# A change to a kernel

A Trainium2 kernel in raw Bass. Each change is traced through the code before it is run; then its result is given, and at the end why.

## The inputs

The reference program's inputs, by name, type and shape:

~~~text
x: float32 [32, 32, 512]
ctx_1024: float32 [32, 257, 512]
L0_xattn_Wq: float32 [512, 512]
L0_xattn_bq: float32 [512]
L0_xattn_Wk: float32 [512, 512]
L0_xattn_bk: float32 [512]
L0_xattn_Wv: float32 [512, 512]
L0_xattn_bv: float32 [512]
L0_xattn_Wo: float32 [512, 512]
L0_xattn_bo: float32 [512]
L0_xattn_raw_thresholds: float32 [16, 1, 1]
L0_attn_Wq: float32 [2, 8, 512, 64]
L0_attn_Wk: float32 [2, 8, 512, 64]
L0_attn_Wv: float32 [2, 8, 512, 64]
L0_attn_Wg: float32 [2, 512, 512]
L0_attn_Wo: float32 [2, 512, 512]
L0_attn_gn_scale: float32 [2, 512]
L0_attn_gn_bias: float32 [2, 512]
L0_attn_ln1_scale: float32 [2, 512]
L0_attn_ln1_bias: float32 [2, 512]
L0_attn_ln2_scale: float32 [2, 512]
L0_attn_ln2_bias: float32 [2, 512]
L0_attn_ffn_w1: float32 [2, 512, 2048]
L0_attn_ffn_w2: float32 [2, 2048, 512]
L0_ffn_router_w: float32 [8, 512]
L0_ffn_w_gate: float32 [8, 1024, 512]
L0_ffn_w_up: float32 [8, 1024, 512]
L0_ffn_w_down: float32 [8, 512, 1024]
~~~

## The kernel

This version passes the check below. Parts that the changes do not touch are left out, as marked.

~~~python
from contextlib import ExitStack
import numpy as np
import concourse.bass as bass
from concourse import mybir
F32 = mybir.dt.float32
F32R = mybir.dt.float32r
I32 = mybir.dt.int32
U32 = mybir.dt.uint32
ALU = mybir.AluOpType
ACT = mybir.ActivationFunctionType
AX = mybir.AxisListType
P = 128
D = 512
DC = D // P
NB, S = 32, 32
TOK = NB * S
NT = TOK // P
BPT = P // S
SK = 257
SKE = SK + 1
CTX_ROW = 3 * P
# ... lines 22 to 33 left out
R_BANK = (2, 2, 2, 2, 2, 0, 1, 2)
# ... lines 35 to 47 left out
VEC = {"bq": 0, "bk": 4, "bv": 8, "thr": 12, "head": 16}
# ... lines 49 to 53 left out
    eng.wait_ge(semaphore, 1)
    eng.wait_ge(semaphore, value)
def to_line(nc, holder, name):
    gap = (LINE_AT + -nc.sbuf_base // 32 * 32) % LINE
    if gap:
        holder(name, [P, gap // 4])
# ... lines 60 to 66 stand in the diff
        last = nc.tensor.matmul(out, lhs(t, a), rhs(t, b), start=start and n == 0, stop=n == len(steps) - 1)
    return last
class Ahead:
    def __init__(self, nc, at):
        def sb(name, shape, dt=F32):
            return nc.alloc_sbuf_tensor_at(name, shape, dt, offset=self.at[name])
# ... lines 73 to 97 left out
def build(nc, a, out, dbg=None):
    with ExitStack() as whole:
# ... lines 100 to 104 left out
        def sem(name):
            taken.append(nc.alloc_semaphore(name))
            return taken[-1]
# ... lines 108 to 112 left out
        bank = [whole.enter_context(nc.psum_tensor(f"bank{i}", [P, 512], F32)) for i in range(8)]
# ... lines 114 to 121 left out
        ident = keep("ident", [P, P])
        ahead = Ahead(nc, nc.sbuf_base)
        A = ahead.A
        cross_attention(nc, a, whole, holder, sem, bank, X, ident, vec, mhalf, x1_stats, ahead)
        end_phase()
        keep("under_A", [P, NT, D])
        if dbg != "x1":
            route = Route(nc, keep, m_mv, m_veps)
            experts = Experts()
            mixture(nc, a, out, whole, holder, sem, bank, X, A, ident, mhalf, route, experts, X_AT)
            retention_layers(nc, a, whole, holder, sem, bank, X, A, ident, vec, mhalf, x1_stats, route, ahead, experts)
            return
        if dbg == "x1":
            done = sem("dbg_done")
# ... lines 136 to 141 left out
def cross_attention(nc, a, whole, holder, sem, bank, X, ident, vec, mhalf, x1_stats, ahead):
    def col(name, c=0):
        return vec[:, VEC[name] + c:VEC[name] + c + 1]
    with ExitStack() as phase:
# ... lines 146 to 148 left out
        vlast = sb("vlast", [P, DC, NB])
# ... lines 150 to 160 left out
        ctx = [sb("ctx0", [P, 2, DC, CTX_ROW], F32R)]
        ctxraw = [sb(f"ctxraw{i}", [P, DC, SK]) for i in range(2)]
        pT = sb("pT", [P, 2, DC, P])
# ... lines 164 to 170 left out
        craw = sb("craw", [P, DC, NB])
# ... lines 172 to 181 left out
        with ExitStack() as inner:
# ... lines 183 to 185 left out
            ctx.append(sbi("ctx1", [P, 2, DC, CTX_ROW], F32R))
# ... lines 187 to 190 left out
            kT = sbi("kT", [P, DC, SK])
# ... lines 192 to 196 left out
            nb = sbi("nb", [P, DC])
            floor = sbi("floor", [P, DC])
            psums = sbi("psums", [P, DC])
            rsum = sbi("rsum", [P, DC])
            ctx_in = [sem("ctx_in0"), sem("ctx_in1")]
            ctx_hi, ctx_lo, zeroed = sem("ctx_hi"), sem("ctx_lo"), sem("zeroed")
# ... lines 203 to 209 stand in the diff
            vl_ps, vl_ok = sem("vl_ps"), sem("vl_ok")
            th_act, th_dve = sem("th_act"), sem("th_dve")
            weights = [(a["xwq"], wq), (a["xwv"], wv), (a["xwk"], wk), (a["xwo"], wo)]
            T_BANK = (0, 1, 5, 6)
            A, xn0 = ahead.A, ahead.xn0
            ahead_w = [(w, half) for w in (ahead.wq, ahead.wk, ahead.wv) for half in range(2)]
            names = "ag ve rs a0 st xh turned xf xn_hi xn_lo w_hi w_lo q_ps k_ps".split()
            e = {n: sem("a_" + n) for n in names}
            ahead_in = [sem(f"a_in{i}") for i in range(WS)]
            tables_in = sem("a_tables")
            k_ps, v_ps, s_ps, p_turned, pv_ps, o_ps = (sem(n) for n in ("k_ps", "v_ps", "s_ps", "p_turned", "pv_ps", "o_ps"))
            k_ok, v_ok = (sem(n) for n in ("k_ok", "v_ok"))
            u_ok, soft_ok, ex_ok, pr_ok, rsum_ok, pn_ok, plast_ok = (
                sem(n) for n in ("u_ok", "soft_ok", "ex_ok", "pr_ok", "rsum_ok", "pn_ok", "plast_ok"))
            pT_ok, spread_ps, olast_ok, oT_ok, oT_biased, oT_hi, oT_lo, x1_sum, x1_ok = (
                sem(n) for n in ("pT_ok", "spread_ps", "olast_ok", "oT_ok", "oT_biased", "oT_hi", "oT_lo", "x1_sum", "x1_ok"))
            qb_ok, x1_measured = sem("qb_ok"), sem("x1_measured")
            ctx_view = a["ctx"]
            with nc.Block() as block:
                @block.sync
                def _(sp):
                    def load(it, k):
                        b = BPT * it + k
                        sp.dma_start(ctxraw[k % 2][:, :, :], ctx_view[bass.ds(b, 1), :, :].rearrange("o p (c n) -> p (o c) n", c=DC)).then_inc(ctx_in[k % 2], 16)
# ... lines 234 to 236 left out
                    sp.dma_start(ident[:, :], a["ident"]).then_inc(id_in, 16)
# ... lines 238 to 245 left out
                    sp.dma_start(ctxraw[0][:, :, :], a["ctx"][0].rearrange("p (c n) -> p c n", c=DC)).then_inc(ctx_in[0], 16)
# ... lines 247 to 255 left out
                    for k in range(2, BPT):
                        sp.wait_ge(ctx_hi, k - 1)
                        sp.wait_ge(ctx_lo, k - 1)
                        load(0, k)
                    with sp.Fori(1, NT - 1) as it:
                        for k in range(BPT):
                            sp.wait_ge(ctx_hi, BPT * it + k - 1)
                            sp.wait_ge(ctx_lo, BPT * it + k - 1)
# ... lines 264 to 266 left out
                    for k in range(BPT):
                        sp.wait_ge(ctx_hi, BPT * (NT - 1) + k - 1)
                        sp.wait_ge(ctx_lo, BPT * (NT - 1) + k - 1)
                        load(NT - 1, k)
                        ahead_load(k)
                    sp.wait_ge(v_ps, 2 * NB)
# ... lines 273 to 277 left out
                        sp.wait_ge(e["w_hi"], j - WS + 1)
                        sp.wait_ge(e["w_lo"], j - WS + 1)
                        ahead_load(j)
                    for i in range(WS):
                        sp.wait_ge(ahead_in[i], 32)
                    sp.wait_ge(tables_in, 64)
# ... lines 284 to 289 stand in the diff
                        pool.wait_ge(veps_ok, i + 1)
                        cols = slice(2 * i, 2 * i + 2) if i < 2 else slice(4, 8)
                        nc.gpsimd.tensor_tensor(rstd[:, cols], veps[:, cols], mhalf[:, 0:cols.stop - cols.start], ALU.pow).then_inc(rstd_ok, 1)
                    def context_lo(it, k, b):
                        pool.wait_ge(ctx_hi, b + 1)
                        nc.gpsimd.tensor_tensor(ctx[k % 2][:, 1, :, 0:SK], ctxraw[k % 2][:, :, :], r(ctx[k % 2][:, 0, :, 0:SK]),
# ... lines 296 to 299 left out
                    def normalise(b):
                        pool.wait_ge(rsum_ok, b + 1)
                        nc.gpsimd.tensor_tensor(pr[:, :, 0:SK], pr[:, :, 0:SK], rsum[:, :].unsqueeze(2).broadcast_to([P, DC, SK]),
                                                ALU.mult).then_inc(pn_ok, 1)
                        pool.wait_ge(pn_ok, b + 1)
                        nc.gpsimd.tensor_tensor(plast[:, :, :], pr[:, :, SK - 1:SK].broadcast_to([P, HPC, XD]),
                                                ones[:, :].unsqueeze(1).broadcast_to([P, HPC, XD]), ALU.mult).then_inc(plast_ok, 1)
                    def body(it, first, last):
                        for k in range(BPT):
                            b = BPT * it + k
                            if not (first and k == 0):
                                pool.wait_ge(s_ps, b)
                            else:
                                pool.wait_ge(q_ok, 2 * DC)
                                nc.gpsimd.memset(r(ctx[1][:, :, :, SK:SKE]), 0.0).then_inc(zeroed, 1)
                            own_queries(b)
                            if not (last and k == BPT - 1):
# ... lines 317 to 321 left out
                            if last and k == BPT - 1:
# ... lines 323 to 339 left out
                def _(act):
                    def weight_hi(i):
                        act.wait_ge(w_in[i], 16)
                        nc.scalar.activation(weights[i][1][:, 0, :, :], raw[i % 3][:, :, :], ACT.Copy).then_inc(w_hi, 1)
                    def query_weight_hi(dc):
                        act.wait_ge(w_in[0], 16)
                        cols = slice(dc * P, (dc + 1) * P)
                        nc.scalar.activation(wq[:, 0, :, cols], raw[0][:, :, cols], ACT.Copy).then_inc(w_hi, 1)
                    def turned_hi(t):
                        act.wait_ge(x_turned, t + 1)
                        nc.scalar.activation(xT[:, 0, :, t * P:(t + 1) * P], bank[T_BANK[t % 4]][:, :].rearrange("p (c n) -> p c n", c=DC),
                                             ACT.Copy).then_inc(xT_hi, 1)
                    def query_hi(n):
                        half, dc = n // 4, n % 4
                        act.wait_ge(q_ps, n + 1)
                        nc.scalar.activation(qT[:, dc, half * 512:(half + 1) * 512], bank[2 + n % 2][:, :], ACT.Identity,
                                             bias=col("bq", dc)).then_inc(q_ok, 1)
                    query_weight_hi(0)
                    turned_hi(0)
                    query_weight_hi(1)
                    turned_hi(1)
                    turned_hi(2)
                    query_weight_hi(2)
                    turned_hi(3)
                    query_weight_hi(3)
                    act.wait_ge(th_dve, 1)
                    nc.scalar.activation(th[:, 2, :], th[:, 0, :], ACT.Exp, scale=-1.0).then_inc(th_act, 1)
                    act.wait_ge(th_act, 1)
                    nc.scalar.activation(th[:, 3, :], th[:, 2, :], ACT.Ln, bias=1.0).then_inc(th_act, 1)
# ... lines 369 to 380 stand in the diff
                    query_hi(5)
                    weight_hi(3)
                    query_hi(6)
                    query_hi(7)
                    def context_hi(k, use, b):
                        act.wait_ge(ctx_in[k % 2], 16 * use)
                        nc.scalar.activation(ctx[k % 2][:, 0, :, 0:SK], ctxraw[k % 2][:, :, :], ACT.Copy).then_inc(ctx_hi, 1)
                    def exps(b):
                        act.wait_ge(soft_ok, 5 * b + 5)
                        for c in range(DC):
                            nc.scalar.activation(ex[:, c, 0:SK], u[:, c, 0:SK], ACT.Exp, bias=nb[:, c:c + 1], scale=sc[:, c:c + 1]).then_inc(ex_ok, 1)
                    def turned(b):
                        for kt in range(2):
                            act.wait_ge(p_turned, 2 * b + kt + 1)
                            nc.scalar.activation(pT[:, kt, :, :], bank[4 + kt][:, :].rearrange("p (c n) -> p c n", c=DC), ACT.Copy).then_inc(pT_ok, 1)
                    def heads_hi(t):
                        act.wait_ge(oT_biased, t + 1)
                        nc.scalar.activation(oT_hl[:, 0, :, :], oT[:, :, :], ACT.Copy).then_inc(oT_hi, 1)
                    def body(it, first, last):
                        for k in range(BPT):
                            b = BPT * it + k
                            begin = first and k == 0
# ... lines 403 to 413 stand in the diff
                            if last and k == BPT - 1:
                                exps(b)
                                turned(b - 1)
                            else:
                                if not begin:
# ... lines 419 to 424 left out
                    def ahead_hi(j):
                        act.wait_ge(ahead_in[j % WS], 16 * (j // WS) + 16)
                        act.wait_ge(qb_ok, NB)
                        w, half = ahead_w[j]
                        nc.scalar.activation(w[:, 0, :, half * 256:(half + 1) * 256], ahead.wraw[j % WS][:, :, :], ACT.Copy).then_inc(e["w_hi"], 1)
                    ahead_hi(0)
                    ahead_hi(1)
                    turned(NB - 1)
# ... lines 433 to 439 left out
                    nc.scalar.activation(xn0[:, 0, :, :], xf, ACT.Copy).then_inc(e["xn_hi"], 1)
# ... lines 441 to 443 left out
                    act.wait_ge(v_ps, 2 * NB)
# ... lines 445 to 447 left out
                def _(dve):
                    def statistics_of(tiles):
                        for t in tiles:
                            dve.wait_ge(x_in[t // 2], 16)
                            nc.vector.bn_stats(stats[:, t, :], X[:, t, :]).then_inc(x_stats, 1)
                        for t in tiles:
                            dve.wait_ge(x_stats, t + 1)
                            nc.vector.bn_aggr(mv[:, t, :], stats[:, t, :]).then_inc(x_aggr, 1)
                        dve.wait_ge(x_aggr, tiles.stop)
                        nc.vector.tensor_scalar(veps[:, tiles.start:tiles.stop], mv[:, tiles.start:tiles.stop, 1], 1e-5, None, ALU.add).then_inc(veps_ok, 1)
                    def normalise_x(t):
                        dve.wait_ge(rstd_ok, min(t // 2, 2) + 1)
                        if t >= 2:
                            dve.wait_ge(x_turned, t - 1)
                        nc.vector.tensor_scalar(xh[:, t % 2, :], X[:, t, :], mv[:, t, 0:1], rstd[:, t:t + 1],
                                                ALU.subtract, ALU.mult).then_inc(xh_ok, 1)
                    def turned_lo(t):
                        dve.wait_ge(xT_hi, t + 1)
                        nc.vector.tensor_tensor(xT[:, 1, :, t * P:(t + 1) * P], bank[T_BANK[t % 4]][:, :].rearrange("p (c n) -> p c n", c=DC),
                                                r(xT[:, 0, :, t * P:(t + 1) * P]), ALU.subtract).then_inc(xT_lo, 1)
# ... lines 468 to 470 left out
                    def query_weight_lo(dc):
                        dve.wait_ge(w_hi, dc + 1)
                        cols = slice(dc * P, (dc + 1) * P)
# ... lines 474 to 476 left out
                    normalise_x(0)
                    normalise_x(1)
                    normalise_x(2)
                    query_weight_lo(0)
                    normalise_x(3)
                    turned_lo(0)
                    query_weight_lo(1)
                    turned_lo(1)
                    turned_lo(2)
                    turned_lo(3)
                    query_weight_lo(2)
                    dve.wait_ge(vec_in, 16)
                    raw_thr = vec[:, VEC["thr"]:VEC["thr"] + DC]
                    nc.vector.scalar_tensor_tensor(th[:, 0, :], raw_thr, -1.0, raw_thr, ALU.mult, ALU.max).then_inc(th_dve, 1)
# ... lines 491 to 499 stand in the diff
                    dve.wait_ge(th_act, 2)
                    dve.wait_ge(th_dve, 2)
                    nc.vector.tensor_tensor(th[:, 4, :], th[:, 1, :], th[:, 3, :], ALU.add).then_inc(th_dve, 1)
                    dve.wait_ge(th_dve, 3)
                    nc.vector.tensor_scalar(thr[:, :], th[:, 4, :], float(np.sqrt(np.float32(XD))), None, ALU.mult).then_inc(th_dve, 1)
                    def weigh(b):
                        for c in range(DC):
                            dve.wait_ge(ex_ok, DC * b + c + 1)
                            nc.vector.scalar_tensor_tensor(pr[:, c, 0:SK], u[:, c, 0:SK], floor[:, c:c + 1], ex[:, c, 0:SK],
# ... lines 509 to 512 left out
                    def last_token(b):
                        dve.wait_ge(spread_ps, b + 1)
                        if not (isinstance(b, int) and b == 0):
                            dve.wait_ge(oT_ok, b)
                        nc.vector.tensor_tensor(olast[:, :, :], bank[6][:, 0:P].rearrange("p (c n) -> p c n", c=DC),
                                                vlast[:, :, bass.ds(b, 1)].broadcast_to([P, DC, S]), ALU.mult).then_inc(olast_ok, 1)
                    def threshold(b):
                        dve.wait_ge(s_ps, b + 1)
                        for g in range(HPC):
                            nc.vector.tensor_scalar(u[:, g, 0:SK], bank[S_BANK[g]][:, 0:SK], thr[:, g:g + 1], None,
                                                    ALU.subtract, ALU.max, accum_out=umax[:, g:g + 1]).then_inc(u_ok, 1)
                    def heads(k, b):
                        dve.wait_ge(pv_ps, b + 1)
                        dve.wait_ge(olast_ok, b + 1)
                        nc.vector.tensor_tensor(oT[:, :, k * S:(k + 1) * S], bank[7][:, 0:P].rearrange("p (c n) -> p c n", c=DC),
                                                olast[:, :, :], ALU.add).then_inc(oT_ok, 1)
                    def bias_heads(t):
                        dve.wait_ge(oT_ok, BPT * (t + 1))
                        nc.vector.tensor_tensor(oT[:, :, :], oT[:, :, :], vec[:, VEC["bv"]:VEC["bv"] + DC].unsqueeze(2).broadcast_to([P, DC, P]),
                                                ALU.add).then_inc(oT_biased, 1)
# ... lines 533 to 546 left out
                    def add_x(t):
                        dve.wait_ge(x1_ok, t + 1)
                        dve.wait_ge(o_ps, t + 1)
                        xt = X[:, bass.ds(t, 1), :].rearrange("p o d -> p (o d)")
                        nc.vector.tensor_tensor(xt, bank[7][:, :], xt, ALU.add).then_inc(x1_sum, 1)
# ... lines 552 to 558 left out
                        dve.wait_ge(e["w_hi"], j + 1)
                        w, half = ahead_w[j]
                        cols = slice(half * 256, (half + 1) * 256)
                        nc.vector.tensor_tensor(w[:, 1, :, cols], ahead.wraw[j % WS][:, :, :], r(w[:, 0, :, cols]), ALU.subtract).then_inc(e["w_lo"], 1)
                    def body(it, first, last=False):
                        for k in range(BPT):
# ... lines 565 to 578 stand in the diff
                                for t in range(NT - 1):
                                    nc.vector.bn_aggr(a_mv[:, t, :], x1_stats[:, t, :]).then_inc(e["ag"], 1)
                                dve.wait_ge(e["ag"], NT - 1)
# ... lines 582 to 587 stand in the diff
                                dve.wait_ge(e["a0"], 1)
                                nc.vector.bn_stats(stats[:, 0, :], A[:, 0, :]).then_inc(e["st"], 1)
                            if not begin:
                                last_token(b - 1)
                            if final:
                                dve.wait_ge(e["st"], 1)
# ... lines 594 to 606 left out
                    heads(BPT - 2, NB - 2)
                    ahead_lo(0)
                    ahead_lo(1)
                    last_token(NB - 1)
# ... lines 611 to 613 left out
                    heads(BPT - 1, NB - 1)
                    bias_heads(NT - 1)
                    ahead_rows(2)
                    project_lo(NT - 1)
                    for j in range(2, 6):
                        ahead_lo(j)
                    for t in range(3, NT - 1):
                        ahead_rows(t)
                    add_x(NT - 1)
# ... lines 623 to 628 stand in the diff
                        if t >= 4:
                            pe.wait_ge(xT_hi, t - 3)
                            pe.wait_ge(xT_lo, t - 3)
                        for c in range(DC):
                            last = nc.tensor.transpose(bank[T_BANK[t % 4]][:, c * P:(c + 1) * P], xh[:, t % 2, c * P:(c + 1) * P], ident[:, :])
                        last.then_inc(x_turned, 1)
                    def query(n):
                        half, dc = n // 4, n % 4
                        if n >= 2:
                            pe.wait_ge(q_ok, n - 1)
                        if n < DC:
                            pe.wait_ge(w_lo, n + 1)
                        products(nc, bank[2 + n % 2][:, :], range(DC), lambda c, h: wq[:, h, c, dc * P:(dc + 1) * P],
                                 lambda c, h: xT[:, h, c, half * 512:(half + 1) * 512]).then_inc(q_ps, 1)
                    for t in range(4):
                        turn_x(t)
                    pe.wait_ge(w_in[1], 16)
                    pe.wait_ge(cl_in, 16)
                    for dc in range(DC):
                        for c in range(DC):
                            last = nc.tensor.matmul(bank[4][:, dc * NB:(dc + 1) * NB], raw[1][:, c, dc * P:(dc + 1) * P], craw[:, c, :],
# ... lines 650 to 658 stand in the diff
                    pe.wait_ge(vl_ok, 1)
                    pe.wait_ge(w_lo, DC + 2)
                    pe.wait_ge(misc_in, 48)
                    def turn(b, ahead_of_end=True):
                        pe.wait_ge(pn_ok, b + 1)
                        if ahead_of_end:
                            pe.wait_ge(u_ok, DC * b + DC + 2)
                        for kt in range(2):
                            for c in range(DC):
                                last = nc.tensor.transpose(bank[4 + kt][:, c * P:(c + 1) * P], pr[:, c, kt * P:(kt + 1) * P], ident[:, :])
                            last.then_inc(p_turned, 1)
                        pe.wait_ge(plast_ok, b + 1)
                        if not (isinstance(b, int) and b == 0):
# ... lines 672 to 682 stand in the diff
                                    rows = slice(g * XD, (g + 1) * XD)
                                    last = nc.tensor.matmul(bank[7][rows, c * S:(c + 1) * S], v[k % 2][:, kt, c * P + g * XD:c * P + (g + 1) * XD],
                                                            pT[:, kt, g, c * S:(c + 1) * S], start=kt == 0, stop=kt == 1)
                        last.then_inc(pv_ps, 1)
                    def score_waits(b, begin):
                        pe.wait_ge(k_ok, DC * b + DC)
# ... lines 689 to 691 left out
                    def score():
                        for g in range(HPC):
                            rows = slice(g * XD, (g + 1) * XD)
                            for c in range(DC):
                                last = nc.tensor.matmul(bank[S_BANK[g]][c * S:(c + 1) * S, 0:SK], qb[rows, c, :], kT[rows, c, :], start=True, stop=True)
# ... lines 697 to 701 left out
                    def body(it, first):
                        for k in range(BPT):
                            b = BPT * it + k
# ... lines 705 to 707 left out
                                pe.wait_ge(zeroed, k + 1)
                            for dc in range(DC):
                                if dc < 2 and not begin:
                                    pe.wait_ge(v_ok, 2 * b - 1 + dc)
                                products(nc, bank[K_BANK[dc]][:, 0:SKE], range(DC), lambda c, h: wk[:, h, c, dc * P:(dc + 1) * P],
                                         lambda c, h: ctx[k % 2][:, h, c, 0:SKE]).then_inc(k_ps, 1)
# ... lines 714 to 735 stand in the diff
                    body(0, True)
# ... lines 737 to 743 stand in the diff
                    for c in range(DC):
# ... lines 745 to 757 stand in the diff
        assert nc.sbuf_base == TAB_AT
        sb("under_tables", [P, 2 * D + 4 * DC + 4 * (E // 2) + 2 * DC * P])
        gn_bc, lnv, rot, decay = ahead.gn_bc, ahead.lnv, ahead.rot, ahead.decay
        mv = sb("r_mv", [P, NT, 2])
        stats = sb("r_stats", [P, NT, 6])
        stats2 = sb("r_stats2", [P, NT, 6])
# ... lines 764 to 819 left out
        m = {n: sem("r_" + n) for n in names}
        out_done = [sem("r_xh_stored"), sem("r_acc_stored"), sem("r_none_stored")]
        w_in = [sem(f"r_w_in{i}") for i in range(WS)]
        f_in = [sem(f"r_f_in{i}") for i in range(FS)]
# ... lines 824 to 835 left out
        with nc.Block() as block:
# ... lines 837 to 940 left out
            def _(act):
# ... lines 942 to 947 left out
                for layer in range(L):
                    n0 = 8 * layer
                    def weights_hi(j, layer=layer):
# ... lines 951 to 956 left out
                        nc.scalar.activation(matrices[j // 2][:, 0, :, j % 2 * 256:(j % 2 + 1) * 256], wraw[j % WS][:, :, :], ACT.Copy).then_inc(m["w_hi"], 1)
                    def scale_columns(dst, name, bk, turned, value, done):
                        act.wait_ge(turned, value)
                        for c in range(DC):
                            nc.scalar.activation(dst[:, c, :], bk[:, c * P:(c + 1) * P], ACT.Identity, scale=lnv[:, name, 0, c:c + 1],
                                                 bias=lnv[:, name, 1, c:c + 1]).then_inc(done, 1)
                    def norm_hi(n, k, bk=bank[6]):
                        scale_columns(xf[0], 0, bk, m["x_turned"], n + 1, m["xf_ok"])
                        act.wait_ge(m["xf_ok"], DC * (n + 1))
                        nc.scalar.activation(xn[k][:, 0, :, :], xf[0][:, :, :], ACT.Copy).then_inc(m["xn_hi"], 1)
                    if layer == 0:
                        act.wait_ge(m["gn_in"], 32)
                    def turned_hi(dst, bk, rows=slice(0, P)):
                        return nc.scalar.activation(dst, bk[rows, :].rearrange("p (c n) -> p c n", c=DC), ACT.Copy)
                    def weights2_hi(k, n):
                        act.wait_ge(m["down_ps"], n + 1)
                        act.wait_ge(f_in[k], 16 // FS * (n - k) + 16)
                        nc.scalar.activation(fw[k][:, 0, :], fraw[k][:, :], ACT.Copy).then_inc(m["f_hi"], 1)
                    def norm2_hi(t):
                        n = n0 + t
                        z, bk = (1, bank[1]) if t < 4 else (t % 2, bank[2])
# ... lines 978 to 980 left out
                        scale_columns(xf[z], 1, bk, m["x2_turned"], n + 1, m["xf2_ok"])
                        act.wait_ge(m["xf2_ok"], DC * (n + 1))
                        nc.scalar.activation(x2T_of(0, t), xf[z][:, :, :], ACT.Copy).then_inc(m["x2_hi"], 1)
                    def body(it, first, last):
                        for k in range(2):
# ... lines 986 to 998 left out
                            nc.scalar.activation(vv[:, :], bank[2][:, :], ACT.Copy).then_inc(m["v_ok"], 1)
# ... lines 1000 to 1005 left out
                            for j, turned in enumerate((qT, kT)):
                                act.wait_ge(m["qk_turned"], 2 * n + j + 1)
                                turned_hi(turned[:, :, :], bank[4 + j]).then_inc(m["qkT_ok"], 1)
# ... lines 1009 to 1012 left out
                            if not begin:
                                act.wait_ge(m["y_turned"], n)
                                turned_hi(yT[:, 0, :, :], bank[6]).then_inc(m["yT_hi"], 1)
# ... lines 1016 to 1020 left out
                    for c in range(2 * FS):
# ... lines 1022 to 1027 left out
                        if c == 2:
                            act.wait_ge(m["y_turned"], n0 + 8)
                            turned_hi(yT[:, 0, :, :], bank[2]).then_inc(m["yT_hi"], 1)
# ... lines 1031 to 1033 left out
                    def router_rows(t):
# ... lines 1035 to 1037 left out
                        nc.scalar.activation(xf[t % 2][:, :, :], bank[R_BANK[t]][:, :].rearrange("p (c n) -> p c n", c=DC), ACT.Copy).then_inc(m["xr_ok"], 1)
# ... lines 1039 to 1065 left out
            def _(dve):
# ... lines 1067 to 1086 left out
                for layer in range(L):
# ... lines 1088 to 1103 left out
                    def heads(z):
                        return z.rearrange("p (h e) -> p h e", e=E)
                    def group_centre(n):
# ... lines 1107 to 1114 left out
                        nc.vector.tensor_tensor(heads(y[:, :]), heads(bank[7][:, :]), gmv[:, :, 0:1].broadcast_to([P, H, E]), ALU.subtract).then_inc(m["cen_ok"], 1)
                    def group_scale(n):
                        dve.wait_ge(m["grs_ok"], n)
                        dve.wait_ge(m["cen_ok"], n)
                        nc.vector.tensor_tensor(heads(y[:, :]), heads(y[:, :]), grs[:, :].unsqueeze(2).broadcast_to([P, H, E]), ALU.mult).then_inc(m["hn_ok"], 1)
# ... lines 1120 to 1124 left out
                    def turned_lo(dst, bk, hi, rows=slice(0, P)):
                        return nc.vector.tensor_tensor(dst, bk[rows, :].rearrange("p (c n) -> p c n", c=DC), r(hi), ALU.subtract)
                    def residual(n, t, bk=bank[0]):
                        dve.wait_ge(m["wo_ps"], n + 1)
                        nc.vector.tensor_tensor(tile_of(A, t), bk[:, :], tile_of(A, t), ALU.add).then_inc(m["res_ok"], 1)
# ... lines 1130 to 1151 left out
                    def body(it, first, last):
                        for k in range(2):
# ... lines 1154 to 1188 left out
                            if not begin:
                                dve.wait_ge(m["yT_hi"], n)
                                turned_lo(yT[:, 1, :, :], bank[6], yT[:, 0, :, :]).then_inc(m["yT_lo"], 1)
# ... lines 1192 to 1203 left out
                    def late_first(c):
                        if c == 0:
                            group_centre(n0 + 8)
                        if c == 2:
                            dve.wait_ge(m["yT_hi"], n0 + 8)
                            turned_lo(yT[:, 1, :, :], bank[2], yT[:, 0, :, :]).then_inc(m["yT_lo"], 1)
# ... lines 1210 to 1317 left out
            def _(pe):
                for n in ("x_turned", "q_ps", "k_ps"):
                    pe.sem_inc(m[n], 1)
                for layer in range(L):
                    n0 = 8 * layer
                    def turn(src, bk):
                        for c in range(DC):
                            last = nc.tensor.transpose(bk[:, c * P:(c + 1) * P], src[:, c * P:(c + 1) * P], ident[:, :])
                        return last
                    def project(which, bk, k):
                        return products(nc, bk[:, :], range(DC), lambda c, h: xn[k][:, h, c, :],
# ... lines 1329 to 1337 left out
                    def project_out(n, bk=bank[0]):
                        pe.wait_ge(m["yT_lo"], n)
                        products(nc, bk[:, :], range(DC), lambda c, h: yT[:, h, c, :],
# ... lines 1341 to 1424 left out
                    def router_turn(t):
# ... lines 1426 to 1428 left out
                        turn(A[:, t, :], bank[R_BANK[t]]).then_inc(m["xm_turned"], 1)
# ... lines 1430 to 1480 left out
                    for half in range(2):
# ... lines 1482 to 1485 left out
                        else:
                            chunks(b, half, begin=True)
                            if half == 0:
                                chunks(b + FS, half, begin=True, c0=FS)
                            with pe.Fori(2 - half, FC // FS - 1) as it:
# ... lines 1491 to 1497 stand in the diff
                router_logits(NT - 1)
                experts.tensor(pe)
def mixture(nc, a, out, whole, holder, sem, bank, X, A, ident, mhalf, route, experts, X_AT):
    with ExitStack() as phase:
        sb = holder(phase)
# ... lines 1503 to 1506 left out
        with ExitStack() as inner:
# ... lines 1508 to 1548 left out
            q = {n: sem("m_" + n) for n in names}
# ... lines 1550 to 1564 left out
            m = {n: sem("e_" + n) for n in names}
            x_in = [sem(f"e_x_in{i}") for i in range(2)]
            w_in = [sem(f"e_w_in{i}") for i in range(PIECES)]
# ... lines 1568 to 1570 left out
            stage_in = sem("e_stage_in")
# ... lines 1572 to 1591 left out
            def stage_hi(act, i):
                act.wait_ge(stage_in, 16 * i + 16)
                nc.scalar.activation(w[staged[i]][:, 0, :, :], raw[G0][:, :, :], ACT.Copy).then_inc(m["w_hi"], 1)
# ... lines 1595 to 1661 left out
            def scalar(act, stored):
                act.wait_ge(q["route"], 2)
                nc.scalar.activation(odds[:, :], diff[:, :], ACT.Exp).then_inc(q["odds_ok"], 1)
                def split_hi(g, pos):
# ... lines 1666 to 1668 left out
                    nc.scalar.activation(w[pos][:, 0, :, :], raw[pos][:, :, :], ACT.Copy).then_inc(m["w_hi"], 1)
# ... lines 1670 to 1674 left out
                def hidden_hi(g, j):
                    act.wait_ge(m["h_turned"], 2 * g + j + 1)
                    nc.scalar.activation(hT[j][:, 0, :, :], bank[5 + j][:, :].rearrange("p (c n) -> p c n", c=DC), ACT.Copy).then_inc(m["h_hi"], 1)
                def x_hi(g, parity):
                    act.wait_ge(m["x_turned"], g + 1)
                    nc.scalar.activation(xT[parity][:, 0, :, :], bank[7][:, :].rearrange("p (c n) -> p c n", c=DC), ACT.Copy).then_inc(m["x_hi"], 1)
                def result(g, n):
# ... lines 1682 to 1684 left out
                    nc.scalar.activation(yb, bank[4][:, :], ACT.Copy).then_inc(m["y_ok"], 1)
# ... lines 1686 to 1708 left out
            def vector(dve):
# ... lines 1710 to 1811 left out
                        split_lo(g + 1, G1)
                        split_lo(g + 1, U1)
                        split_lo(g + 1, D0)
                tiles(dve, body)
                hidden_lo(NG - 1, 1)
                dve.wait_ge(m["step_ps"], PIECES * NG)
# ... lines 1818 to 1829 stand in the diff
                    for n in range(k * NT, (k + 1) * NT):
                        last = nc.tensor.matmul(bank[5][:, 0:3 * NGE], row_hot[:, n, :], carried[:, n, :, :].rearrange("p v g -> p (v g)"),
                                                start=n == 0, stop=n == 2 * NT - 1)
                last.then_inc(q["table_ps"], 1)
                def wide(g, parity, pos, bk):
                    pe.wait_ge(m["w_lo"], done(g, pos))
                    products(nc, bk[:, :], range(DC), lambda c, h: xT[parity][:, h, c, :], lambda c, h: w[pos][:, h, c, :]).then_inc(m["step_ps"], 1)
# ... lines 1837 to 1842 left out
                def turn(src, bk, semaphore):
                    for c in range(DC):
                        last = nc.tensor.transpose(bk[:, c * P:(c + 1) * P], src[:, c * P:(c + 1) * P], ident[:, :])
                    last.then_inc(semaphore, 1)
                def turn_x(g, parity):
                    pe.wait_ge(x_in[parity], 16 * ((g - parity) // 2 + 1) if isinstance(g, int) else 8 * (g - parity) + 16)
                    turn(xin[parity], bank[7], m["x_turned"])
# ... lines 1850 to 1854 left out
                def body(g, parity):
# ... lines 1856 to 1864 left out
                    if not end:
                        turn_x(g + 1, 1 - parity)
# ... lines 1867 to 1873 left out
                    if not begin:
                        pe.wait_ge(m["hid_ok"], 2 * g)
                    wide(g, parity, U1, bank[3])
                    if not begin:
                        pe.wait_ge(m["y_ok"], g)
# ... lines 1879 to 1887 stand in the diff
                pe.wait_ge(m["w_lo"], PIECES * NG)
                down(D1, 1)
            experts.stage_load, experts.stage_hi, experts.stage_lo = stage_load, stage_hi, stage_lo
            experts.sync, experts.gpsimd, experts.scalar, experts.vector, experts.tensor = sync, gpsimd, scalar, vector, tensor
def chunked(w):
# ... lines 1893 to 1895 left out
def position_tables():
# ... lines 1897 to 1911 left out
    return np.tile(rot, (BPT, 1, 1)).astype(f), decay.astype(f)
def arrays_of(inputs):
    g = {k: np.asarray(v) for k, v in inputs.items()}
    out = {"x": g["x"].reshape(TOK, D)}
    ctx = g["ctx_1024"]
    cT = ctx.transpose(0, 2, 1).reshape(NB, DC, P, SK).transpose(0, 2, 1, 3)
    out["ctx"] = cT.reshape(NB, P, DC * SK)
    out["ctx_last"] = ctx[:, SK - 1, :].T.reshape(DC, P, NB).transpose(1, 0, 2)
# ... lines 1920 to 1922 left out
    vecs = [by_partition(g["L0_xattn_" + k]) for k in ("bq", "bk", "bv")]
    vecs.append(np.repeat(thr.reshape(DC, HPC).T, S, axis=1).T)
# ... lines 1925 to 1927 left out
    out["ident"] = np.eye(P, dtype=np.float32)
# ... lines 1929 to 1959 left out
def kernel(**inputs):
# ... lines 1961 to 1969 left out
    return result.results[0]["out"].reshape(NB, S, D)
~~~

## The check

Each version is built for the chip and then run in the instruction-level simulator with its race detector on. The run must end, and the outputs must be finite and agree with the reference within bounds. A version can fail by a data race, a semaphore race, a deadlock, NaN or inf, wrong values, a read of memory that it has not written, or a refusal by the build. The simulator fills memory that was never written with NaN and refuses most reads of bytes that still belong to an earlier tile.

## Change 1, to the kernel above

~~~diff
--- before.py
+++ after.py
@@ -60,7 +60,7 @@
     assert nc.sbuf_base % LINE == LINE_AT
 def spin(nc, bk, ident, n):
     for _ in range(n):
-        nc.tensor.matmul(bk[:, 0:P], ident[:, :], ident[:, :], start=True, stop=True)
+        nc.tensor.matmul(bk[:, 0:P], ident, ident, start=True, stop=True)
 def products(nc, out, terms, lhs, rhs, start=True):
     steps = [(t, a, b) for t in terms for a, b in PARTS]
     for n, (t, a, b) in enumerate(steps):
@@ -203,7 +203,7 @@
             x_in = [sem(f"x_in{i}") for i in range(4)]
             vec_in, id_in, cl_in, misc_in = sem("vec_in"), sem("id_in"), sem("cl_in"), sem("misc_in")
             w_in = [sem(f"w_in{i}") for i in range(4)]
-            half_set, x_stats, x_aggr, veps_ok, rstd_ok = sem("half_set"), sem("x_stats"), sem("x_aggr"), sem("veps_ok"), sem("rstd_ok")
+            half_set, warm_set, x_stats, x_aggr, veps_ok, rstd_ok = sem("half_set"), sem("warm_set"), sem("x_stats"), sem("x_aggr"), sem("veps_ok"), sem("rstd_ok")
             xh_ok, x_turned, xT_hi, xT_lo = sem("xh_ok"), sem("x_turned"), sem("xT_hi"), sem("xT_lo")
             w_hi, w_lo = sem("w_hi"), sem("w_lo")
             q_ps, q_ok = sem("q_ps"), sem("q_ok")
@@ -284,6 +284,7 @@
                 @block.gpsimd
                 def _(pool):
                     nc.gpsimd.memset(mhalf[:, :], -0.5).then_inc(half_set, 1)
+                    nc.gpsimd.memset(pT[:, 0, 0, :], 1.0).then_inc(warm_set, 1)
                     nc.gpsimd.memset(r(ctx[0][:, :, :, SK:SKE]), 0.0).then_inc(zeroed, 1)
                     pool.wait_ge(half_set, 1)
                     for i in range(3):
@@ -369,12 +370,16 @@
                     act.wait_ge(vl_ps, 1)
                     nc.scalar.activation(vlast[:, :, :], bank[4][:, 0:DC * NB].rearrange("p (c n) -> p c n", c=DC), ACT.Copy).then_inc(vl_ok, 1)
                     act.wait_ge(vec_in, 16)
-                    for n in range(4):
-                        query_hi(n)
-                        turned_hi(4 + n)
-                        if n == 1:
-                            act.wait_ge(ctx_in[0], 16)
-                            nc.scalar.activation(ctx[0][:, 0, :, 0:SK], ctxraw[0][:, :, :], ACT.Copy).then_inc(ctx_hi, 1)
+                    query_hi(0)
+                    turned_hi(4)
+                    turned_hi(5)
+                    query_hi(1)
+                    turned_hi(6)
+                    query_hi(2)
+                    turned_hi(7)
+                    act.wait_ge(ctx_in[0], 16)
+                    nc.scalar.activation(ctx[0][:, 0, :, 0:SK], ctxraw[0][:, :, :], ACT.Copy).then_inc(ctx_hi, 1)
+                    query_hi(3)
                     weight_hi(1)
                     query_hi(4)
                     weight_hi(2)
@@ -403,11 +408,13 @@
                             for dc in range(DC):
                                 act.wait_ge(k_ps, DC * b + dc + 1)
                                 nc.scalar.activation(kT[:, dc, :], bank[K_BANK[dc]][:, 0:SK], ACT.Identity, bias=col("bk", dc)).then_inc(k_ok, 1)
-                                if dc == 3 and k == 1 and not first:
+                                if dc == 0 and k == 2 and not first:
                                     heads_hi(it - 1)
                                 if dc == 1 and not (last and k == BPT - 1):
                                     context_hi(k + 1, 2 * it + (k + 1) // 2 + 1, b + 1)
                             act.wait_ge(v_ps, 2 * b + 1)
+                            if not (first and k < 2):
+                                act.wait_ge(pv_ps, b - 1)
                             nc.scalar.activation(v[k % 2][:, 0, :], bank[0][:, :], ACT.Copy).then_inc(v_ok, 1)
                             act.wait_ge(v_ps, 2 * b + 2)
                             nc.scalar.activation(v[k % 2][:, 1, :], bank[1][:, :], ACT.Copy).then_inc(v_ok, 1)
@@ -491,9 +498,14 @@
                     nc.vector.tensor_scalar(th[:, 1, :], raw_thr, 0.0, None, ALU.max).then_inc(th_dve, 1)
                     query_weight_lo(3)
                     statistics_of(range(4, 8))
-                    for n in range(4):
-                        normalise_x(4 + n)
-                        turned_lo(4 + n)
+                    normalise_x(4)
+                    normalise_x(5)
+                    turned_lo(4)
+                    normalise_x(6)
+                    turned_lo(5)
+                    normalise_x(7)
+                    turned_lo(6)
+                    turned_lo(7)
                     weight_lo(1)
                     weight_lo(2)
                     weight_lo(3)
@@ -565,14 +577,10 @@
                             b = BPT * it + k
                             begin = first and k == 0
                             if k == BPT - 1 and not first:
+                                add_x(it - 1)
                                 statistics(it - 1)
                             final = last and k == BPT - 1
                             if k == 2 and not first:
-                                add_x(it - 1)
-                            if not (first and k < 2):
-                                heads((k - 2) % BPT, b - 2)
-                            if k == 1 and not first:
-                                bias_heads(it - 1)
                                 project_lo(it - 1)
                             if final:
                                 dve.wait_ge(x1_measured, NT - 1)
@@ -582,6 +590,10 @@
                                 nc.vector.tensor_scalar(a_veps[:, 0:NT - 1], a_mv[:, 0:NT - 1, 1], 1e-5, None, ALU.add).then_inc(e["ve"], 1)
                             threshold(b)
                             softmax_terms(b)
+                            if not (first and k < 2):
+                                heads((k - 2) % BPT, b - 2)
+                            if k == 1 and not first:
+                                bias_heads(it - 1)
                             if final:
                                 dve.wait_ge(e["rs"], 1)
                                 ahead_rows(0)
@@ -623,6 +635,8 @@
                     statistics(NT - 1)
                 @block.tensor
                 def _(pe):
+                    pe.wait_ge(warm_set, 1)
+                    spin(nc, bank[7], pT[:, 0, 0, :], 20)
                     pe.wait_ge(id_in, 16)
                     def turn_x(t):
                         pe.wait_ge(xh_ok, t + 1)
@@ -650,9 +664,14 @@
                                                     start=c == 0, stop=c == DC - 1)
                     last.then_inc(vl_ps, 1)
                     pe.wait_ge(xT_lo, 4)
-                    for n in range(4):
-                        query(n)
-                        turn_x(4 + n)
+                    query(0)
+                    turn_x(4)
+                    turn_x(5)
+                    query(1)
+                    turn_x(6)
+                    query(2)
+                    turn_x(7)
+                    query(3)
                     pe.wait_ge(xT_lo, NT)
                     for n in range(4, 8):
                         query(n)
@@ -672,11 +691,12 @@
                             pe.wait_ge(olast_ok, b)
                         nc.tensor.matmul(bank[6][:, 0:P], plast[:, :, :].rearrange("p g n -> p (g n)"), ident[:, :],
                                          start=True, stop=True).then_inc(spread_ps, 1)
-                    def attend(k, b, t_sum):
+                    def attend_waits(b, t_sum):
                         pe.wait_ge(pT_ok, 2 * b + 2)
                         pe.wait_ge(v_ok, 2 * b + 2)
                         if t_sum is not None:
                             pe.wait_ge(x1_sum, t_sum)
+                    def attend(k):
                         for c in range(DC):
                             for kt in range(2):
                                 for g in range(HPC):
@@ -714,22 +734,27 @@
                                 if dc == 1 and first and k == 1:
                                     pe.wait_ge(u_ok, 2)
                                 if dc == 1 and not (first and k < 2):
-                                    if not (first and k == 2):
-                                        pe.wait_ge(oT_ok, b - 2)
-                                    attend((k - 2) % BPT, b - 2, it if k == 2 and not first else None)
+                                    pe.wait_ge(pT_ok, 2 * b - 2)
                             pe.wait_ge(k_ok, DC * b + 1)
                             for c in range(DC):
                                 if c == DC - 1:
                                     score_waits(b, begin)
+                                    if not (first and k < 2):
+                                        if not (first and k == 2):
+                                            pe.wait_ge(oT_ok, b - 2)
+                                        attend_waits(b - 2, it if k == 3 and not first else None)
                                 for n, (i, j) in enumerate(PARTS):
                                     last = nc.tensor.matmul(bank[0][:, :], ctx[k % 2][:, i, c, 0:P], wv[:, j, c, :],
                                                             start=c == 0 and n == 0, stop=c == DC - 1 and n == len(PARTS) - 1)
                             last.then_inc(v_ps, 1)
                             score()
+                            if not (first and k < 2):
+                                attend((k - 2) % BPT)
                             pe.wait_ge(k_ok, DC * b + 2)
                             products(nc, bank[1][:, :], range(DC), lambda c, h: ctx[k % 2][:, h, c, P:2 * P],
                                      lambda c, h: wv[:, h, c, :]).then_inc(v_ps, 1)
-                            if k == 1 and not first:
+                            if k == 2 and not first:
+                                pe.wait_ge(oT_ok, b - 1)
                                 project(it - 1)
                             if not begin:
                                 turn(b - 1)
@@ -737,7 +762,9 @@
                     with pe.Fori(1, NT) as it:
                         body(it, False)
                     pe.wait_ge(oT_ok, NB - 2)
-                    attend(BPT - 2, NB - 2, None)
+                    spin(nc, bank[7], ident[:, :], 10)
+                    attend_waits(NB - 2, None)
+                    attend(BPT - 2)
                     turn(NB - 1, False)
                     pe.wait_ge(e["xh"], 1)
                     pe.wait_ge(u_ok, DC * NB)
@@ -745,13 +772,16 @@
                         last = nc.tensor.transpose(bank[2][:, c * P:(c + 1) * P], xh[:, 0, c * P:(c + 1) * P], ident[:, :])
                     last.then_inc(e["turned"], 1)
                     pe.wait_ge(oT_ok, NB - 1)
-                    attend(BPT - 1, NB - 1, None)
+                    attend_waits(NB - 1, None)
+                    attend(BPT - 1)
+                    spin(nc, bank[5], ident[:, :], 7)
                     pe.wait_ge(e["xn_lo"], 1)
                     pe.wait_ge(e["w_lo"], 2)
                     products(nc, bank[0][:, :], range(DC), lambda c, h: xn0[:, h, c, :], lambda c, h: ahead.wq[:, h, c, :]).then_inc(e["q_ps"], 1)
                     project(NT - 1)
                     pe.wait_ge(e["w_lo"], 4)
                     products(nc, bank[1][:, :], range(DC), lambda c, h: xn0[:, h, c, :], lambda c, h: ahead.wk[:, h, c, :]).then_inc(e["k_ps"], 1)
+                    spin(nc, bank[5], ident[:, :], 10)
 def retention_layers(nc, a, whole, holder, sem, bank, X, A, ident, vec, mhalf, x1_stats, route, ahead, experts):
     with ExitStack() as phase:
         sb = holder(phase)
@@ -1491,7 +1521,7 @@
                                 chunks(b + FS * it, half)
                             chunks(b + FC - FS, half, end=True)
                 for t in range(NT // 2, NT):
-                    spin(nc, bank[R_BANK[t]], ident, 7 if t == NT // 2 else 3)
+                    spin(nc, bank[R_BANK[t]], ident[:, :], 7 if t == NT // 2 else 3)
                     router_turn(t)
                     if t > NT // 2:
                         router_logits(t - 1)
@@ -1818,12 +1848,12 @@
                 dve.wait_ge(m["acc_in"], 16)
                 nc.vector.tensor_tensor(yb, bank[4][:, :], last_acc, ALU.add).then_inc(m["y_ok"], 1)
             def tensor(pe):
-                spin(nc, bank[6], ident, 6)
+                spin(nc, bank[6], ident[:, :], 6)
                 pe.wait_ge(q["both_ok"], 1)
                 flat = both[:, :, :].rearrange("p t e -> p (t e)")
                 nc.tensor.matmul(bank[4][:, 0:NT * NE], upper, flat, start=True, stop=True)
                 nc.tensor.matmul(bank[4][:, NT * NE:2 * NT * NE], ones, flat, start=True, stop=True).then_inc(q["cnt_ps"], 1)
-                spin(nc, bank[6], ident, 32)
+                spin(nc, bank[6], ident[:, :], 32)
                 pe.wait_ge(q["carried_ok"], 3)
                 for k in range(2):
                     pe.wait_ge(q["rows_ok"], k + 1)
@@ -1879,9 +1909,9 @@
                     pe.wait_ge(m["h_lo"], 2 * g + 1)
                     pe.wait_ge(m["w_lo"], done(g, D0))
                     down(D0, 0)
-                spin(nc, bank[6], ident, 14)
+                spin(nc, bank[6], ident[:, :], 14)
                 turn_x(0, 0)
-                spin(nc, bank[6], ident, 4)
+                spin(nc, bank[6], ident[:, :], 4)
                 tiles(pe, body)
                 turn_hidden(NG - 1, 1)
                 pe.wait_ge(m["h_lo"], 2 * NG)
~~~

### Trace

1. Hunks in order.
 - `spin`: takes its operand as an access pattern; it writes columns 0 to 127 of a bank.
 - New semaphore `warm_set`; Pool memsets `pT[:, 0, 0, :]` to 1.0.
 - ACT prologue: `query_hi`/`turned_hi` reordered, context copy moved.
 - ACT body: `heads_hi(it - 1)` goes from k=1, dc=3 to k=2, dc=0; new wait `pv_ps >= b - 1` before the writes of `v[k % 2]`.
 - DVE prologue: `normalise_x`/`turned_lo` reordered.
 - DVE body: `add_x` moves to k=3, `project_lo` to k=2, `heads` and `bias_heads` after `softmax_terms`.
 - PE start: 20 spins in bank 7. PE prologue reordered.
 - `attend` split; in the body it runs after `score()`; `project` moves to k=2 with a new `oT_ok` wait.
 - PE tail: spins in banks 7 and 5. Four later `spin` calls get `ident[:, :]`.

2. Is the first spin legal and its data written? `pe.wait_ge(warm_set, 1)` follows the memset's increment, the only one shown. The operand is [128,128] fp32 in SBUF on both sides, and the output is 128 fp32 columns of one bank. The first later writer of `pT` is `turned(0)`, which waits `p_turned`, incremented by PE after the spins; the Trainium skill says matmuls start and complete in program order. Bank 7 is next written by `attend`, with `start=kt == 0`. Whether `pT` shares bytes with another buffer is in left-out lines; nothing printed suggests it.

3. Does the prologue order deadlock? PE: q0, t4, t5, q1, t6, q2, t7, q3. DVE: n4, n5, lo4, n6, lo5, n7, lo6, lo7. ACT: q0, t4, t5, q1, t6, q2, t7, context, q3.
 n4 and n5 need `x_turned` 3 and 4, already reached by the first four turns. t4 needs `xh_ok` 5 and t5 needs 6, both given before lo4. ACT t4 raises `xT_hi` to 5, which frees lo4. n6 needs `x_turned` 5 (t4) and n7 needs 6 (t5). q2 needs `q_ok` 1 and q3 needs 2, from ACT's q0 and q1, both earlier in its queue. t6 needs `xh_ok` 7 from n6, with no need of q2. Every wait points backwards, so the chain runs out.

4. Are the prologue banks and xh slots safe? Turns 4 to 7 use banks 0, 1, 5, 6 again. `turn_x(t)` waits `xT_hi` and `xT_lo` at t-3, and `pe.wait_ge(xT_lo, 4)` already stands before q0. The two xh slots: n6 rewrites slot 0 after `x_turned` 5, so turn 4 has read it. Query banks 2 and 3 alternate under `q_ok` n-1. The context copy keeps its `ctx_in[0]` 16 wait, and no item ACT must pass before it depends on it.

5. `v` lifetime: `attend(b-2)` now reads `v[k % 2]` after PE has signalled `v_ps` 2b+1. Could ACT overwrite it first? ACT waits `pv_ps >= b - 1`, and `attend(b-2)` raises `pv_ps` to exactly b-1. At b=2 the value is 1, at b=4 it is 3, at b=31 it is 30. b=0 and 1 have no earlier reader. Does that wait form a cycle? Among what PE needs before `attend` are `pT_ok` 2b-2, `v_ok` 2b-2 and `oT_ok` b-2, these three from bodies up to b-1, and at k=3 `x1_sum`, which `add_x(it - 1)` raises at the start of DVE's body b after `o_ps` from k=2; `score_waits` shows `k_ok` 4b+4, which ACT gives before the new wait. None of the printed values is produced behind it.

6. `pT` lifetime: ACT `turned(b-1)` overwrites `pT` after `p_turned` 2(b-1)+1, sent by `turn(b-1)`, which PE issues after `attend(b-2)`. Ordered by PE program order.

7. Removed waits at dc=1: they were `oT_ok`, `pT_ok`, `v_ok`, and `x1_sum` inside `attend`. `pT_ok` 2b-2 stays at dc=1, guarding banks 4 and 5 against `turned(b-2)` should K products use them. K products at dc 0 and 1 keep their `v_ok` waits. The old `oT_ok` b-2 reached `heads(b-3)`, which stood before `threshold(b-1)`, so it could not have been protecting that threshold's score banks. The remaining waits reappear in `attend_waits`.

8. Bank 7 at a middle trip, it=3, b=12 to 15.
 k=0: `attend(10)` after `oT_ok` 10, so heads(9) has read.
 k=1: `attend(11)` after `oT_ok` 11.
 k=2: `attend(12)` after `oT_ok` 12; then `pe.wait_ge(oT_ok, b - 1)` with 13, so heads(12) has read, and `project(2)` writes bank 7.
 k=3: `attend(13)` waits `oT_ok` 13 and `x1_sum` 3, which `add_x(2)` raises.
 First trip: b=2 has no earlier bank 7 reader; b=3 waits `oT_ok` 1. No reader is left behind.

9. Cycles at k=2 and k=3? DVE at b=14 runs `project_lo(2)`, threshold(14), softmax terms, heads(12), later `last_token(13)`. `project_lo` depends on ACT `heads_hi(2)`, which waits `oT_biased` 3, from DVE's k=1. heads(12) needs `pv_ps` 13, given before PE's project wait, and `olast_ok` 13 from `last_token(12)` at b=13. `last_token(13)` needs `spread_ps` 14, which PE gives after project, and DVE has passed heads(12) by then. At b=15 DVE begins with `add_x(2)`, waiting `o_ps` 3 from PE's k=2; PE's k=3 attend waits for it. Forward only. `x1_ok` is raised in left-out lines; `add_x` only comes later than before.

10. `oT` and `oT_hl`. Does heads(12) overwrite `oT` columns 0 to 31 while ACT copies them? `project_lo(2)` precedes it on DVE and must subtract ACT's high half; its wait is left out, though the move does not alter it. `bias_heads(2)` waits `oT_ok` 12, covering heads(11) just above. `heads_hi(3)` rewrites `oT_hl` only after heads(15), whose attend stands behind `project(2)` on PE.

11. `add_x` directly before `statistics`: the second reads what the first writes on the same engine, and the Trainium skill warns that DVE order alone is not enough. The body of `statistics` is left out, so its own wait cannot be read here; the printed lines show no missing one.
 `olast`: `last_token(b-1)` waits `oT_ok` b-1, which heads(b-2), now later in the body but still before it, supplies.

12. Tail. Spins in bank 7 come after `oT_ok` NB-2 = 30, so heads(29) has read, and add_x(6) was awaited at k=3. `attend(30)` restarts the bank. Bank 5's 7 spins follow `attend_waits(NB-1)`, with `pT_ok` 64, so ACT's last read of bank 5 is over; `u_ok` 128 covers any score read. The closing 10 spins touch only bank 5, while the live results lie in 0, 1 and 7. DVE heads(30), heads(31), `bias_heads` and `add_x(7)` keep their order; `project` comes after `pv_ps` 32 and its `oT_lo` chain, so heads(31) has read bank 7.

13. Do all `spin` callers match? The four printed old callers now pass `ident[:, :]`, and the new ones pass patterns. No printed call gives a bare handle.

14. Weighing: no fault followed from the printed lines. The riskiest new access is the late `attend(b-2)` read of `v[k % 2]`, closed by `act.wait_ge(pv_ps, b - 1)`; next is `project` in bank 7, closed by `pe.wait_ge(oT_ok, b - 1)`. What remains is the left-out inside of `statistics`, the Pool body and the bank tables. The forecast is a pass.

Verdict before the run: it passes the check (chance of passing: 82 in 100).

### Result

The version passed the check. It also gave the right result on a Trainium2 chip.

## Why change 1 passed

A near version failed with a data race:

~~~text
RaceCondition: Single-core race (core 0)
READ(v0) without proper synchronization with prior op WRITE(v0) which is Activation instruction #57, but this READ is only synchronized with Activation instructions through #56.
Prior Instruction I-471 : ACT Activation wait:S[v_ps]>=5 out=[dt.float32@v0_set:[[1024, 128], [1, 512]]] in=[dt.float32@bank0_set:[[512, 128], [1, 512]], 0, 1, 0] func=ActivationFunctionType.Copy  update:S[v_ok]++1
Current Instruction I-1979 :  PE Matmult out=[dt.float32@bank7_set:[[512, 32], [1, 32]]] in=[dt.float32@pT_set:[[1024, 128], [1, 32]], dt.float32@v0_set:[[1024, 128], [1, 32]]] start_tensor_calc=True stop_tensor_calc=False tile_size=(128, 32) tile_position=(0, 0) 
~~~

From that version to this one:

~~~diff
--- before.py
+++ after.py
@@ -414,4 +414,6 @@
                                     context_hi(k + 1, 2 * it + (k + 1) // 2 + 1, b + 1)
                             act.wait_ge(v_ps, 2 * b + 1)
+                            if not (first and k < 2):
+                                act.wait_ge(pv_ps, b - 1)
                             nc.scalar.activation(v[k % 2][:, 0, :], bank[0][:, :], ACT.Copy).then_inc(v_ok, 1)
                             act.wait_ge(v_ps, 2 * b + 2)
~~~

The riskiest place is the lifetime of `v[k % 2]`. This change moves the PE reads of `attend(b-2)` from inside the K products, before PE signalled `v_ps` 2b+1, to after `score()`, behind that signal. ACT's old wait, `act.wait_ge(v_ps, 2 * b + 1)`, therefore no longer implies that the reads of tile b-2 are over.

What keeps it right is `if not (first and k < 2): act.wait_ge(pv_ps, b - 1)`: `attend(b-2)` raises `pv_ps` to b-1 on its last matmul, so ACT writes only afterwards. No cycle follows: PE's printed waits before that `attend` need ACT increments given earlier, or DVE's `oT_ok` and, at k=3, `x1_sum`, whose printed waits lead back to nothing behind the new wait.

The near version lacks exactly those two lines. Its message names the pair: the ACT copy I-471, writing v0 after `S[v_ps]>=5`, so b=2, and the PE matmul I-1979 reading v0 into bank7, covered only through Activation #56 while the write is #57. With b=2 the reader is `attend(0)`, whose `v_ok` wait of 2 predates that write.

The rule, that a write over a buffer must be ordered after its earlier reader's completion, comes from the code and the message; the skill's architecture page says engines synchronise only through semaphores. In the kernel before the change, PE order protected the copy: `attend` preceded the `v_ps` increment.

The trace in hindsight. Step 5 decided it: it asked whether ACT could overwrite `v[k % 2]` first and closed that with the `pv_ps` wait; its values 1, 3 and 30 for b=2, 4 and 31 recount correctly. Step 8's bank 7 counts also hold.

Step 7 holds for `v_ok` and `x1_sum` but is too broad, if `oT_ok` is meant as well, at "The remaining waits reappear in `attend_waits`": that function holds `pT_ok`, `v_ok` and `x1_sum` only; the `oT_ok` wait of b-2 stands in the body just before the call. Steps 1 and 13 miscount the old `spin` callers as four: the diff changes five, one before `router_turn`, two ahead of the count and table matmuls in `tensor`, and two around `turn_x(0, 0)`; all five pass `ident[:, :]`, so the conclusion stands.

Step 11 rested on left-out lines of `statistics`, and step 10 on the left-out wait of `project_lo`; step 2 left the placement of `pT` open. The pass settles these for the simulator, and the correct chip result shows no harm in that run.

To carry over. When a matmul that reads a double-buffered tile is moved past the semaphore increment that lets another engine refill that tile, check that the refilling engine waits on a semaphore raised by the moved matmul itself or by a later matmul.
